# A change to a kernel

A Trainium2 kernel in Tile for eight cores. Each change is traced through the code before it is run; then its result is given, and at the end why.

## The inputs

From the reference program:

~~~python
kernel_name = 'mk_audio_tower_d1_tok_audfeat512_r4_3d3e04'
~~~

The reference program's inputs, by name, type and shape, before any split over the cores:

~~~text
x: bfloat16 [32, 375, 128]
L0_tok_W: bfloat16 [128, 640]
L0_tok_b: bfloat16 [128]
L0_tok_gamma: bfloat16 [128]
L0_tok_beta: bfloat16 [128]
L0_attn_Wqkv: bfloat16 [128, 384]
L0_attn_bqkv: bfloat16 [384]
L0_attn_Wout: bfloat16 [128, 128]
L0_attn_bout: bfloat16 [128]
L0_attn_ln_gamma: bfloat16 [128]
L0_attn_ln_beta: bfloat16 [128]
L0_attn_decay_logits: bfloat16 [8]
L0_ffn_gate_w: bfloat16 [8, 128]
L0_ffn_w1: bfloat16 [8, 128, 128]
L0_ffn_b1: bfloat16 [8, 128]
L0_ffn_w2: bfloat16 [8, 128, 128]
L0_ffn_b2: bfloat16 [8, 128]
L0_ffn_sw1: bfloat16 [128, 128]
L0_ffn_sb1: bfloat16 [128]
L0_ffn_sw2: bfloat16 [128, 128]
L0_ffn_sb2: bfloat16 [128]
~~~

## The kernel

This version passes the check below. Parts that the changes do not touch are left out, as marked.

~~~python
import random
from concourse import mybir
import concourse.bass as bass
from concourse.libnrt import PhysicalAddress, get_dma_mask_from_physical, logical_to_physical_core_id
F32 = mybir.dt.float32
BF = mybir.dt.bfloat16
AF = mybir.ActivationFunctionType
OP = mybir.AluOpType
AX = mybir.AxisListType
ET = mybir.EngineType
NB = 4
T = 371
TP = 384
EPS = 1e-5
def input_shard_spec():
    return {"x": (("core_a", "core_b", "hbm"), None, None)}
class Graph:
    NBANK = 7
    TICK = 3413.0
    def __init__(self):
        self.ops = []
# ... lines 22 to 25 left out
    def op(self, eng, dur, fn, r=(), w=(), ps=(), lat=0, bias=0, alt=(), cols=None, after=()):
        i = len(self.ops)
        deps = set(after)
        for s in tuple(r) + tuple(ps):
            deps.update(self.writers.get(s, ()))
        for s in tuple(w):
            deps.update(self.writers.get(s, ()))
            deps.update(self.readers.get(s, ()))
        for s in r:
            self.readers.setdefault(s, set()).add(i)
        for s in tuple(w) + (tuple(ps) if eng == "PE" else ()):
            self.writers.setdefault(s, set()).add(i)
        for s in ps:
            self.psrefs.setdefault(s, set()).add(i)
        ch = [(eng, dur, fn)] + list(alt)
        self.ops.append(dict(lab=f"{w}{ps}", ch=ch, deps=sorted(deps), ps=tuple(ps), lat=lat, bias=bias, after=after,
                             cols=dur * 1.2 if cols is None else cols))
        return i
    @staticmethod
    def hop(a, b):
        if a == b:
            return 0 if a == "PE" else 130
        if a == "PE":
            return 200
# ... lines 50 to 56 stand in the diff
        for i, o in enumerate(self.ops):
            for d in o["deps"]:
                succ[d].append(i)
        cp = [0.0] * n
        for i in range(n - 1, -1, -1):
# ... lines 62 to 68 stand in the diff
        free = {}
        banks = [0.0] * self.NBANK
        psleft = {s: len(v) for s, v in self.psrefs.items()}
        held = {}
        order, bankof = [], {}
        ticks = {}
        arrive = [None] * n
        while ready:
# ... lines 77 to 80 left out
            for i in ready:
                o = self.ops[i]
                need = [s for s in o["ps"] if s not in held]
                if need and mfree is None:
                    continue
                bt = None
                for c, (eng, dur, fn) in enumerate(o["ch"]):
                    t = free.get(eng, 0.0)
                    for d in o["deps"]:
                        e, de, lat = done[d]
# ... lines 91 to 115 stand in the diff
                ticks[k] = ticks.get(k, 0) + o["cols"]
            for s in o["ps"]:
                if s not in held:
                    k = min((k for k in range(self.NBANK) if k not in taken), key=lambda k: banks[k])
                    held[s] = k
                    taken.add(k)
                    bankof[s] = k
            end = t + dur
            free[eng] = end
            done[i] = (end, eng, o["lat"])
            for s in o["ps"]:
                psleft[s] -= 1
# ... lines 128 to 152 stand in the diff
    out = outs[0]
    V, S, G, P = nc.vector, nc.scalar, nc.gpsimd, nc.tensor
    x = ins["x"]
    g = Graph()
    op = g.op
    with (
        tc.sbuf_pool(name="const", bufs=1) as cp,
        tc.psum_pool(name="ps", bufs=1) as pp,
        tc.tile_pool(name="dr", bufs=1, space=bass.MemoryType.DRAM) as dr,
    ):
        S.preload_act_table_set("natural_log_exp_and_others")
        banks = [pp.tile([128, 512], F32, name=f"bank{k}") for k in range(8)]
        fz = cp.tile([128, 256], BF, name="fz")
        def ps(sym, p, shape, dt=F32):
            ap = banks[g.bank[sym]][:]
            if dt is BF:
                ap = ap.bitcast(BF)
            n = 1
            for d in shape:
                n *= d
            ap = ap[0:p, 0:n]
            if len(shape) == 2:
                ap = ap.rearrange("p (a b) -> p a b", b=shape[1])
            elif len(shape) == 3:
                ap = ap.rearrange("p (a b c) -> p a b c", b=shape[1], c=shape[2])
            return ap
        def sb(name, shape, dt=BF):
            return cp.tile(shape, dt, name=name)
# ... lines 181 to 185 left out
        vecs = sb("vecs", [32, 128])
        wqkv_raw = sb("wqkv_raw", [128, 384])
        wout_raw = sb("wout_raw", [128, 128])
        bvrow = sb("bvrow", [128, 128])
        gam3 = sb("gam3", [128, 128])
        dec_bc = sb("dec_bc", [128, 8])
        w1 = sb("w1", [128, 9, 128])
        w2 = sb("w2", [128, 9, 128])
        b2 = sb("b2", [128, 128])
        ident = sb("ident", [128, 128])
# ... lines 196 to 198 left out
        cmat = sb("cmat", [128, 128])
        bmask = sb("bmask", [128, 8, 17])
        emask = sb("emask", [128, 2], F32)
        sel = sb("sel", [128, 3, 128])
        selg = sb("selg", [128, 3, 128])
        sel9 = sb("sel9", [128, 8, 128])
        tix = sb("tix", [128, 3, 8], F32)
        lbase = sb("lbase", [128, 8], F32)
        lnb = sb("lnb", [128, 8], F32)
        lt0 = sb("lt0", [128, 3, 8], F32)
        LT = sb("LT", [128, 3, 8], F32)
        epst = sb("epst", [128, 3, 8], F32)
        LTb = sb("LTb", [128, 3, 8, 16])
        WT = sb("WT", [128, 5, 128])
        colA = sb("colA", [128, 4], F32)
        cols = sb("cols", [128, 32], F32)
        colk = sb("colk", [128, 1], F32)
# ... lines 216 to 219 left out
        wq = sb("wq", [128, 384])
        rs_ = sb("rs_", [128, 1], F32)
        wz = sb("wz", [128, 128])
        colb = sb("colb", [128, 10])
        gateT = sb("gateT", [128, 8])
        boc = sb("boc", [128, 1], F32)
        w1c = sb("w1c", [128, 9, 128])
        allst = sb("allst", [128, 8, 24], F32)
# ... lines 228 to 230 left out
        ad = sb("ad", [128, 3], F32)
        xv = x[:, :, :].rearrange("b (p j) f -> p b j f", j=3)
        xi = []
        def dma(q, eng, o, i, r=(), w=(), lat=2200, bias=0):
            k = op(q, 400, lambda: eng.dma_start(out=o, in_=i), r=r, w=w, lat=lat, bias=bias,
                   after=() if bias or q != "SP" else tuple(xi))
            if bias and q == "SP":
                xi.append(k)
        with tc.collective(replica_groups=[list(range(8))], shared_outs=[allst[:], land[:]], sems=1 + NB) as cc:
# ... lines 240 to 248 left out
            VS = []
            def vload(a, b, src):
                VS.append(f"vecs{a}")
                dma("SP", nc.sync, vecs[a:b, :], src, r=["vecs"], w=[f"vecs{a}"])
            vload(3, 5, ins["L0_attn_bqkv"][0:256].rearrange("(o c) -> o c", o=2))
            vload(23, 24, row("L0_attn_ln_beta"))
            dma("SP", nc.sync, wqkv_raw[:], ins["L0_attn_Wqkv"][:, :], w=["wqkvr"])
            vload(22, 23, row("L0_attn_bout"))
            vload(14, 22, ins["L0_ffn_gate_w"][:, :])
            dma("SP", nc.sync, bvrow[0:1, :], ins["L0_attn_bqkv"][256:384].rearrange("(o c) -> o c", o=1), r=["bvz"], w=["bvrow"])
            dma("SP", nc.sync, wout_raw[:], ins["L0_attn_Wout"][:, :], w=["woutr"])
            vload(5, 6, row("L0_ffn_sb1"))
            vload(6, 14, ins["L0_ffn_b1"][:, :])
            dma("SP", nc.sync, w1[:, 0:8], ins["L0_ffn_w1"][:, :, :].rearrange("e h f -> h e f"), w=["w1"], lat=4000)
            dma("SP", nc.sync, w1[:, 8], ins["L0_ffn_sw1"][:, :], w=["w1s"])
            dma("SP", nc.sync, w2[:, 0:8], ins["L0_ffn_w2"][:, :, :].rearrange("e f h -> f e h"), w=["w2"], lat=4000)
            dma("SP", nc.sync, w2[:, 8], ins["L0_ffn_sw2"][:, :], w=["w2s"])
            dma("SP", nc.sync, b2[0:8, :], ins["L0_ffn_b2"][:, :], r=["b2z"], w=["b2"])
            dma("SP", nc.sync, b2[8:9, :], row("L0_ffn_sb2"), r=["b2z"], w=["b2s"])
            def mk_ident():
# ... lines 269 to 275 stand in the diff
               w=["gam3"], lat=2500)
            op("DVE", 80, lambda: V.memset(r[:, :, T:TP], 0.0), w=["rpad"])
            op("DVE", 150, lambda: V.memset(ones_row[:], 1.0), w=["ones_row"])
            op("DVE", 20, lambda: V.memset(ocol[:], 1.0 / 128), w=["ocol"])
            op("DVE", 20, lambda: V.memset(epsc[:], EPS), w=["epsc"])
            def mk_mask():
                G.memset(mask01[:], 1.0)
                G.affine_select(out=mask01[:], in_=mask01[:], compare_op=OP.is_ge, fill=0.0, base=0,
                                pattern=[[1, 128]], channel_multiplier=-1)
            op("POOL", 400, mk_mask, w=["mask01"])
            def mk_bmask():
                G.memset(bmask[:], 1.0)
                G.affine_select(out=bmask[:], in_=bmask[:], compare_op=OP.is_ge, fill=0.0, base=0,
                                pattern=[[-16, 8], [0, 17]], channel_multiplier=1)
# ... lines 290 to 317 stand in the diff
                    P.transpose(pw[:, i, :], wt_raw[:, i * 128:(i + 1) * 128], ident[:])
            op("PE", 540, t_w, r=["wt", "ident"], ps=["pw"], bias=20)
            op("DVE", 400, lambda: V.tensor_copy(WT[:], ps("pw", 128, [5, 128], BF)), ps=["pw"], w=["WT"], bias=20)
# ... lines 321 to 353 stand in the diff
                    for j in range(3):
                        P.transpose(px[:, j, 0:125], x_sb[:, b, j, :], ident[0:125, 0:125])
                op("PE", 320, t_x, r=[f"x{b}", "ident"], ps=[f"px{b}"], bias=20)
                def c_x(b=b):
                    o = xT[:, b, :].rearrange("f (p j) -> f p j", j=3)
                    i = ps(f"px{b}", 128, [3, 128], BF)[:, :, 0:125].rearrange("f j p -> f p j")
                    return o, i
                op("ACT", 363, lambda c_x=c_x: S.copy(*c_x()), alt=[("DVE", 455, lambda c_x=c_x: V.tensor_copy(*c_x()))], ps=[f"px{b}"], w=[f"xT{b}"], bias=20)
                def m_x(b=b):
                    ph = ps(f"ph{b}", 128, [T])
                    for i in range(5):
                        P.matmul(ph, WT[:, i, :], xT[:, b, i:i + T], start=(i == 0), stop=(i == 4))
                op("PE", 1545, m_x, r=[f"xT{b}", "WT"], ps=[f"ph{b}"], bias=20)
# ... lines 367 to 372 stand in the diff
                cc.wait_inc(cc.sems[0], 16, acquire=[allst[:]])
            op("POOL", 50, xchg, r=[f"bst{b}" for b in range(NB)], w=["allst"], lat=1100, bias=20)
            op("DVE", 300, lambda: V.bn_aggr(mv[:], allst[:]), r=["allst"], w=["mv"], bias=20)
            op("ACT", 100, lambda: S.activation(gv[:, 3:4], mv[:, 1:2], AF.Ln, bias=epsc[:, 0:1]), r=["mv", "epsc"], w=["gv3"], bias=20)
            op("ACT", 100, lambda: S.activation(gv[:, 2:3], gv[:, 3:4], AF.Exp, scale=-0.5), r=["gv3"], w=["gv2"], bias=20)
            op("DVE", 70, lambda: V.tensor_scalar(gv[:, 1:2], mv[:, 0:1], -1.0, None, OP.mult), r=["mv"], w=["gv1"], bias=20)
            op("DVE", 70, lambda: V.tensor_tensor(ad[:, 0:1], gv[:, 2:3], colA[:, 1:2], OP.mult), r=["gv2", "colA"], w=["ad0"], bias=20)
            op("DVE", 70, lambda: V.scalar_tensor_tensor(ad[:, 1:2], ad[:, 0:1], gv[:, 1:2], colA[:, 2:3], OP.mult, OP.add),
               r=["ad0", "gv1", "colA"], w=["ad"], bias=20)
            op("DVE", 70, lambda: V.tensor_tensor(ad[:, 2:3], ad[:, 1:2], cols[:, 23:24], OP.add), r=["ad", "cols"], w=["ad2"])
            def batch(b):
                bi = NB - 1 - b
                N = lambda s: f"{s}.{b}"
                def t(name, shape, dt=BF):
                    return cp.tile(shape, dt, name=f"{name}_{b}")
                def o(eng, dur, fn, r=(), w=(), ps_=(), lat=0, alt=(), cols=None):
                    glob = {"ad", "cols", "colA", "colk", "ident", "ocol", "sel", "selg", "wq", "LT", "LTb", "epst", "bvrow",
                            "ones_row", "emask", "mask01", "bmask", "wz", "boc", "gateT", "w1c0", "w1c3", "w1c6", "w2", "w2s",
                            "b2", "b2s", "rpad", "ad0", "ad2", "r0", "sel9"}
                    f_ = lambda L: [s if s in glob else N(s) for s in L]
                    op(eng, dur, fn, r=f_(r), w=f_(w), ps=f_(ps_), lat=lat, bias=bi, alt=alt, cols=cols)
                def rstd_ops(src, n, p, name, srcsym):
                    lnv = t(name + "l", [p, n], F32)
                    rr = t(name, [p, n])
                    o("ACT", 96, lambda: S.activation(lnv[:], src, AF.Ln), r=[srcsym], w=[name + "l"])
                    o("ACT", 96, lambda: S.activation(rr[:], lnv[:], AF.Exp, scale=-0.5), r=[name + "l"], w=[name])
                    return rr
                def bcast_ops(rr, rsym, p, sl, slsym, name):
                    rT = t(name + "T", [128, p])
                    o("POOL", 140, lambda: G.memset(rT[:], 0.0), w=[name + "T"])
                    o("PE", 60, lambda: P.transpose(ps(N(name + "t"), 3, [p], BF), rr[:], ident[0:p, 0:p]),
                      r=[rsym, "ident"], ps_=[name + "t"])
                    o("DVE", 131, lambda: V.tensor_copy(rT[0:3], ps(N(name + "t"), 3, [p], BF)), ps_=[name + "t"], w=[name + "T"])
# ... lines 406 to 411 left out
                def meanvar_ops(src, srcq, w, name, s1, s2):
                    ss = t(name + "s", [w, 3], F32)
                    ve = t(name + "v", [w, 3], F32)
                    def f():
                        pst = ps(N(name), w, [3, 2])
                        for j in range(3):
                            P.matmul(pst[:, j, 0:1], src[:, j * w:(j + 1) * w], ocol[:], start=True, stop=True)
                            P.matmul(pst[:, j, 1:2], srcq[:, j * w:(j + 1) * w], ocol[:], start=True, stop=True)
                    o("PE", 180, f, r=[s1, s2, "ocol"], ps_=[name], cols=6)
                    o("ACT", 75, lambda: S.activation(ss[:], ps(N(name), w, [3, 2])[:, :, 0], AF.Square), ps_=[name], w=[name + "s"])
                    o("DVE", 75, lambda: V.scalar_tensor_tensor(ve[:], ps(N(name), w, [3, 2])[:, :, 1], EPS, ss[:], OP.add, OP.subtract),
# ... lines 423 to 425 left out
                hr = t("hr", [128, 372])
                hq = t("hq", [128, TP])
                xh = t("xh", [128, TP])
                big1 = t("big1", [128, 9 * 372])
                E2 = big1[:, 0:2 * TP].rearrange("p (w t) -> p w t", w=2)
                Rk = big1[:, 2 * TP:3 * TP]
                Em = big1[:, 3 * TP:5 * TP].rearrange("p (w t) -> p w t", w=2)
                h1 = big1[:].rearrange("p (e t) -> p e t", e=9)
                f = t("f", [128, 2, TP])
# ... lines 435 to 440 stand in the diff
                vp = t("vp", [128, 3, 8, 17])
                o("DVE", 85, lambda: V.tensor_copy(vp[:, :, :, 16], LT[:]), r=["LT"], w=["vp1"])
                o("DVE", 290, lambda: V.tensor_scalar(h[:], r[:, b, :], ad[:, 0:1], ad[:, 1:2], OP.mult, OP.add),
# ... lines 444 to 450 stand in the diff
                o("DVE", 470, lambda: V.tensor_tensor(xh[:], prs(), h[:], OP.mult), r=["h"], ps_=["b1"], w=["xh"])
                for w in (1, 0):
                    pn = f"pqk{w}"
                    o("PE", 320, lambda w=w, pn=pn: P.matmul(ps(N(pn), 128, [TP]), wq[:, w * 128:(w + 1) * 128], xh[:],
                                                            start=True, stop=True), r=["xh", "wq"], ps_=[pn])
                    o("ACT", 464, lambda w=w, pn=pn: S.activation(E2[:, w, :], ps(N(pn), 128, [TP]), AF.Exp,
                                                                  bias=cols[:, 3 + w:4 + w]), r=["cols"], ps_=[pn], w=[f"E{w}"])
                    o("DVE", 170, lambda w=w: V.tensor_scalar(Em[:, w, :], E2[:, w, :], 1.0, None, OP.min),
                      r=[f"E{w}"], w=[f"Em{w}"])
                    if w == 1:
                        o("ACT", 464, lambda w=w, pn=pn: S.activation(Rk, ps(N(pn), 128, [TP]), AF.Relu,
                                                                      bias=cols[:, 3 + w:4 + w]), r=["cols"], ps_=[pn], w=["Rk"])
                        o("POOL", 864, lambda: G.tensor_tensor(f[:, 1, :], Em[:, 1, :], Rk, OP.add), r=["Em1", "Rk"], w=["f1"],
                          alt=[("DVE", 270, lambda: V.tensor_tensor(f[:, 1, :], Em[:, 1, :], Rk, OP.add))])
                    else:
                        o("DVE", 530, lambda w=w, pn=pn: V.scalar_tensor_tensor(f[:, 0, :], ps(N(pn), 128, [TP]), colk[:, 0:1],
                                                                               Em[:, 0, :], OP.add, OP.max),
                          r=["Em0", "colk"], ps_=[pn], w=["f0"])
                def mm_v():
                    pvv = ps(N("pvv"), 128, [3, 128])
                    for j in range(3):
                        P.matmul(pvv[:, j, :], xh[:, j * 128:(j + 1) * 128], wq[:, 256:384], start=True, stop=False)
                        P.matmul(pvv[:, j, :], ones_row[:], bvrow[:], start=False, stop=True)
                o("PE", 660, mm_v, r=["xh", "wq", "ones_row", "bvrow"], ps_=["pvv"])
                o("DVE", 470, lambda: V.tensor_tensor(vp[:, :, :, 0:16],
                                                      ps(N("pvv"), 128, [3, 128]).rearrange("p j (h f) -> p j h f", f=16),
# ... lines 477 to 483 stand in the diff
                        P.transpose(pkt[:, j, :], f[:, 1, j * 128:(j + 1) * 128], ident[:])
                o("PE", 214, t_k, r=["f1", "ident"], ps_=["pkt"])
                o("ACT", 264, lambda: S.copy(kt[:], ps(N("pkt"), 128, [2, 128], BF)), ps_=["pkt"], w=["kt"],
                  alt=[("DVE", 330, lambda: V.tensor_copy(kt[:], ps(N("pkt"), 128, [2, 128], BF)))])
                def mm_s():
                    pS = ps(N("pS"), 128, [2, 136])
                    v0 = vp[:, 0].rearrange("p h f -> p (h f)")
                    v1 = vp[:, 1].rearrange("p h f -> p (h f)")
                    P.matmul(pS[:, 0, :], kt[:, 0, :], v0, start=True, stop=True)
                    P.matmul(pS[:, 1, :], kt[:, 0, :], v0, start=True, stop=False)
                    P.matmul(pS[:, 1, :], kt[:, 1, :], v1, start=False, stop=True)
                o("PE", 330, mm_s, r=["kt", "vp", "vp1"], ps_=["pS"])
                o("DVE", 350, lambda: V.tensor_tensor(Sb[:], ps(N("pS"), 128, [2, 136]),
                                                      bmask[:].rearrange("p h f -> p (h f)").unsqueeze(1).to_broadcast([128, 2, 136]),
                                                      OP.mult), r=["bmask"], ps_=["pS"], w=["Sb"])
                for i, js in ((0, (0, 1)), (2, (0, 1)), (1, (0, 1)), (3, (0, 1)), (0, (2,)), (2, (2,)), (1, (2,)), (3, (2,))):
                    nj = len(js)
                    pn = f"pA{i}{js[0]}"
                    def mm_a(i=i, js=js, nj=nj, pn=pn):
                        pA = ps(N(pn), 128, [nj, 2, 128])
                        for k, j in enumerate(js):
                            P.matmul(pA[:, k], f[32 * i:32 * i + 32, 1, j * 128:(j + 1) * 128],
                                     qm[32 * i:32 * i + 32, :, j * 128:(j + 1) * 128], start=True, stop=True,
                                     tile_position=(32 * i, 0))
                    o("PE", 215 * nj, mm_a, r=["f1", "qm0", "qm1"], ps_=[pn], cols=64 * nj)
# ... lines 509 to 524 stand in the diff
                        if j:
                            P.matmul(po[:, j].rearrange("p h f -> p (h f)"), f[:, 0, j * 128:(j + 1) * 128], Sb[:, j - 1, :],
                                     start=True, stop=False, skip_group_check=True)
                        for hd in range(8):
                            P.matmul(po[:, j, hd, :], A[:, hd // 2, j, hd % 2, :], vp[:, j, hd, :],
                                     start=(j == 0), stop=True, skip_group_check=True)
                    o("PE", 300, mm_o, r=[f"A{j}{i}" for i in range(4)] + ["vp", "vp1", "f0"] + (["Sb"] if j else []), ps_=["po"])
# ... lines 532 to 535 left out
                o("DVE", 95, lambda: V.tensor_tensor(den[:], pov()[:, :, :, 16], epst[:], OP.add), r=["epst"], ps_=["po"], w=["den"])
                o("DVE", 220, lambda: V.reciprocal(rec[:], den[:]), r=["den"], w=["rec"])
                o("DVE", 470, lambda: V.tensor_tensor(on[:], pov()[:, :, :, 0:16], rec[:].unsqueeze(3).to_broadcast([128, 3, 8, 16]),
                                                      OP.mult), r=["rec"], ps_=["po"], w=["on"])
                oT = t("oT", [128, TP])
                def t_o():
                    pot = ps(N("pot"), 128, [3, 128], BF)
                    for j in range(3):
                        P.transpose(pot[:, j, :], on[:, j].rearrange("p h f -> p (h f)"), ident[:])
                o("PE", 320, t_o, r=["on", "ident"], ps_=["pot"])
                o("ACT", 371, lambda: S.copy(oT[:], ps(N("pot"), 128, [3 * 128], BF)), ps_=["pot"], w=["oT"],
                  alt=[("DVE", 465, lambda: V.tensor_copy(oT[:], ps(N("pot"), 128, [3 * 128], BF)))])
                zs = t("zs", [128, 372])
                zq = t("zq", [128, 372])
                o("PE", 310, lambda: P.matmul(ps(N("pzz"), 128, [372]), wz[:], oT[:, 0:372], start=True, stop=True),
                  r=["wz", "oT"], ps_=["pzz"])
                o("ACT", 454, lambda: S.activation(zs[:], ps(N("pzz"), 128, [372]), AF.Identity, bias=boc[:, 0:1]),
# ... lines 553 to 559 stand in the diff
                        P.matmul(pzv[:, j:j + 1], zq[:, j * 124:(j + 1) * 124], ocol[:], start=True, stop=True)
                o("PE", 90, mm_zv, r=["zq", "ocol"], ps_=["pzv"])
                zv = t("zv", [124, 3], F32)
                o("DVE", 75, lambda: V.tensor_scalar(zv[:], ps(N("pzv"), 124, [3]), EPS, None, OP.add), ps_=["pzv"], w=["zv"])
                rz = rstd_ops(zv[:], 3, 124, "rz", "zv")
                prz = bcast_ops(rz, "rz", 124, selg, "selg", "b2c")
                t1 = t("t1", [128, 372])
# ... lines 567 to 577 stand in the diff
                x2 = t("x2", [128, 372])
                o("DVE", 460, lambda: V.tensor_tensor(x2[:], pr2(), h2[:], OP.mult), r=["h2"], ps_=["b3"], w=["x2"])
                def mm_g():
                    pg = ps(N("pg"), 124, [3, 8])
                    for j in range(3):
                        P.matmul(pg[:, j, :], x2[:, j * 124:(j + 1) * 124], gateT[:], start=True, stop=True)
                o("PE", 90, mm_g, r=["x2", "gateT"], ps_=["pg"])
                m8 = t("m8", [124, 3, 8], F32)
                dl = t("dl", [124, 3, 8], F32)
                ge = t("ge", [124, 3, 8], F32)
                ex = t("ex", [124, 3, 8], F32)
                em = t("em", [124, 3, 8], F32)
                zz = t("zz", [124, 2, 3], F32)
                dn = t("dn", [124, 3], F32)
                rd = t("rd", [124, 3], F32)
# ... lines 593 to 599 stand in the diff
                for j in range(3):
                    o("DVE", 73, lambda j=j: V.max(out=m8[:, j, :], in_=pgv()[:, j, :]), ps_=["pg"], w=[f"m8{j}"])
                ms = ["m80", "m81", "m82"]
                o("DVE", 94, lambda: V.tensor_tensor(dl[:], pgv(), m8[:, :, 0:1].to_broadcast([124, 3, 8]), OP.subtract),
                  r=ms, ps_=["pg"], w=["dl"])
                o("ACT", 113, lambda: S.activation(ex[:], dl[:], AF.Exp), r=["dl"], w=["ex"])
                o("DVE", 94, lambda: V.tensor_tensor(ge[:], pgv(), m8[:, :, 1:2].to_broadcast([124, 3, 8]), OP.is_ge),
                  r=ms, ps_=["pg"], w=["ge"])
                o("DVE", 94, lambda: V.tensor_tensor(em[:], ge[:], ex[:], OP.mult), r=["ge", "ex"], w=["em"])
                o("DVE", 94, lambda: V.tensor_reduce(out=zz[:, 0], in_=ex[:], op=OP.add, axis=AX.X), r=["ex"], w=["zz0"])
                o("DVE", 94, lambda: V.tensor_reduce(out=zz[:, 1], in_=em[:], op=OP.add, axis=AX.X), r=["em"], w=["zz1"])
                o("DVE", 72, lambda: V.scalar_tensor_tensor(dn[:], zz[:, 0], 1e-20, zz[:, 1], OP.mult, OP.add), r=["zz0", "zz1"], w=["dn"])
                o("DVE", 88, lambda: V.reciprocal(rd[:], dn[:]), r=["dn"], w=["rd"])
                o("DVE", 94, lambda: V.tensor_tensor(cw[:, :, 0:8], em[:], rd[:].unsqueeze(2).to_broadcast([124, 3, 8]), OP.mult),
                  r=["em", "rd"], w=["cw"])
                def t_c():
                    pct = ps(N("pct"), 9, [3, 124], BF)
                    for j in range(3):
                        P.transpose(pct[:, j, :], cw[:, j, :], ident[0:124, 0:124])
                o("PE", 320, t_c, r=["cw", "ident"], ps_=["pct"])
                o("ACT", 361, lambda: S.copy(cT[0:9], ps(N("pct"), 9, [372], BF)), ps_=["pct"], w=["cT"],
                  alt=[("DVE", 455, lambda: V.tensor_copy(cT[0:9], ps(N("pct"), 9, [372], BF)))])
# ... lines 622 to 628 left out
                for e in (8, 0, 1, 2, 3, 4, 5, 6, 7):
                    pn = f"pz{e}"
                    o("PE", 310, lambda e=e, pn=pn: P.matmul(ps(N(pn), 128, [372]), w1c[:, e, :], x2[:], start=True, stop=True),
                      r=["x2", "w1c0", "w1c3", "w1c6"], ps_=[pn])
                    o("ACT", 454, lambda e=e, pn=pn: S.activation(h1[:, e, :], ps(N(pn), 128, [372]), AF.Relu,
                                                                  bias=cols[:, 6 + e:7 + e] if e < 8 else cols[:, 5:6]),
                      r=["cols"], ps_=[pn], w=[f"h1{e}"],
                      alt=[("DVE", 520, lambda e=e, pn=pn: V.tensor_scalar(h1[:, e, :], ps(N(pn), 128, [372]),
                                                                           cols[:, 6 + e:7 + e] if e < 8 else cols[:, 5:6], 0.0,
                                                                           OP.add, OP.max))])
                if b != NB - 1:
                    for e in range(0, 8, 2):
                        hcf = lambda en, e=e: en.tensor_tensor(hc[:, e:e + 2, :], h1[:, e:e + 2, :], C[:, e:e + 2, :], OP.mult)
                        o("DVE", 456, lambda hcf=hcf: hcf(V), r=[f"h1{e}", f"h1{e + 1}", f"C{e // 4}"], w=[f"hc{e}"],
                          alt=[("POOL", 1545, lambda hcf=hcf: hcf(G))])
                else:
                    for e in range(8):
                        pn = f"pC{e}"
                        o("PE", 310, lambda e=e, pn=pn: P.matmul(ps(N(pn), 128, [372]), sel9[:, e, :], cT[:], start=True, stop=True),
                          r=["cT", "sel9"], ps_=[pn])
                        o("DVE", 455, lambda e=e, pn=pn: V.tensor_tensor(hc[:, e, :], ps(N(pn), 128, [372]), h1[:, e, :], OP.mult),
                          r=[f"h1{e}"], ps_=[pn], w=[f"hc{e}"])
                tv = lambda ap: ap.rearrange("p (t j) -> p j t", j=3)
                def py1():
                    py = ps(N("py"), 124, [3, 128])
# ... lines 654 to 660 left out
                        py = ps(N("py"), 124, [3, 128])
# ... lines 662 to 693 left out
            V.memset(fz[:], 0.0)
            filler = lambda: P.matmul(banks[7][:, 0:256], fz[:, 0:128], fz[:], start=True, stop=True)
            for b in range(NB):
                g.op("PE", 0, lambda: None, r=[f"r{b}"], w=[f"r.{b}"])
                batch(b)
            for b in range(NB):
# ... lines 700 to 704 stand in the diff
~~~

## The check

Each version is built for the chip and then run in the instruction-level simulator with its race detector on. The run must end, and the outputs must be finite and agree with the reference within bounds. A version can fail by a data race, a semaphore race, a deadlock, NaN or inf, wrong values, a read of memory that it has not written, or a refusal by the build. The simulator fills memory that was never written with NaN and refuses most reads of bytes that still belong to an earlier tile. Tile gives a tile its slot at its first write; tiles of one tag take their slots in the order in which the code first writes them, while other ready work may be reordered; a deadlock over slots is found when the kernel is built.

## Change 1, to the kernel above

~~~diff
--- before.py
+++ after.py
@@ -50,7 +50,7 @@
         if b == "PE":
             return 175
         return 150
-    def schedule(self, gain, win, seed=0, jitter=0.0):
+    def schedule(self, gain, win, load=1.0, seed=0, jitter=0.0):
         rng = random.Random(seed)
         n = len(self.ops)
         succ = [[] for _ in range(n)]
@@ -62,7 +62,7 @@
             o = self.ops[i]
             cp[i] = o["ch"][0][1] * (0.6 if o["ch"][0][0] == "PE" else 1.0) + max(
                 [(o["lat"] or self.hop(o["ch"][0][0], self.ops[s]["ch"][0][0])) + cp[s] for s in succ[i]], default=0)
-        pri = [cp[i] + gain * self.ops[i]["bias"] + rng.uniform(-jitter, jitter) for i in range(n)]
+        pri = [cp[i] + (1e6 if self.ops[i]["bias"] >= 20 else gain * self.ops[i]["bias"]) + rng.uniform(-jitter, jitter) for i in range(n)]
         left = [len(o["deps"]) for o in self.ops]
         ready = {i for i in range(n) if not left[i]}
         done = [None] * n
@@ -91,25 +91,16 @@
                         t = max(t, e + (0 if d in o["after"] else lat or self.hop(de, eng)))
                     if need:
                         t = max(t, mfree)
-                    if bt is None or t + dur < bt[0]:
-                        bt = (t + dur, t, c)
+                    cost = t + dur * (load if eng == "DVE" else 1.0)
+                    if bt is None or cost < bt[0]:
+                        bt = (cost, t, c)
                 cand.append((bt[1], i, bt[2]))
             assert cand, "psum deadlock"
             tmin = min(c[0] for c in cand)
             t, i, c = max((c for c in cand if c[0] <= tmin + win), key=lambda c: pri[c[1]])
             o = self.ops[i]
             eng, dur, fn = o["ch"][c]
-            fill = 0
             if eng == "PE":
-                f0 = free.get("PE", 0.0)
-                while True:
-                    k = int(f0 // self.TICK)
-                    fd = 256 / (1.95 if ticks.get(k - 1, 0) >= 3060 else 1.2)
-                    if f0 + fd + 60 > t or ticks.get(k, 0) > 3300:
-                        break
-                    fill += 1
-                    f0 += fd
-                    ticks[int(f0 // self.TICK)] = ticks.get(int(f0 // self.TICK), 0) + 256
                 if ticks.get(int(t // self.TICK) - 1, 0) >= 3060:
                     dur = dur * 0.62
                 k = int((t + dur) // self.TICK)
@@ -128,25 +119,23 @@
                 if not psleft[s]:
                     banks[held.pop(s)] = end + (175 if eng != "PE" else 0)
             ready.discard(i)
-            order.append((t, i, c, fill))
+            order.append((t, i, c))
             for s in succ[i]:
                 left[s] -= 1
                 if not left[s]:
                     ready.add(s)
         assert len(order) == n
         return max(d[0] for d in done), order, bankof
-    def emit(self, trials, filler):
+    def emit(self, trials):
         best = None
         for tr in trials:
             res = self.schedule(*tr)
             if best is None or res[0] < best[0]:
                 best = res
         self.bank = best[2]
-        for t, i, c, fill in best[1]:
-            for _ in range(fill):
-                filler()
+        for t, i, c in best[1]:
             ret = self.ops[i]["ch"][c][2]()
-            print("EMIT", int(t), int(self.ops[i]["ch"][c][1]), self.ops[i]["ch"][c][0], fill, getattr(getattr(ret, "ins", ret), "name", None), self.ops[i]["lab"])
+            print("EMIT", int(t), int(self.ops[i]["ch"][c][1]), self.ops[i]["ch"][c][0], 0, getattr(getattr(ret, "ins", ret), "name", None), self.ops[i]["lab"])
         print("PRED", best[0]); return best[0]
 def kernel(tc, ins, outs):
     nc = tc.nc
@@ -269,7 +258,7 @@
                 G.memset(ident[:], 1.0)
                 G.affine_select(out=ident[:], in_=ident[:], compare_op=OP.is_equal, fill=0.0, base=0,
                                 pattern=[[1, 128]], channel_multiplier=-1)
-            op("POOL", 400, mk_ident, w=["ident"])
+            op("POOL", 2390, mk_ident, w=["ident"])
             op("POOL", 600, lambda: G.dma_start(out=dec_bc[:], in_=ins["L0_attn_decay_logits"][:].partition_broadcast(128)),
                w=["dec"], lat=2500)
             op("POOL", 600, lambda: G.dma_start(out=gam3[:], in_=ins["L0_attn_ln_gamma"][:].partition_broadcast(128)),
@@ -290,28 +279,9 @@
                 G.affine_select(out=bmask[:], in_=bmask[:], compare_op=OP.is_ge, fill=0.0, base=15,
                                 pattern=[[16, 8], [0, 17]], channel_multiplier=-1)
             op("POOL", 750, mk_bmask, w=["bmask"])
-            def mk_emask():
-                for w in range(2):
-                    V.tensor_reduce(out=emask[:, w:w + 1], in_=bmask[:, w:8:2, 0:1].rearrange("p h o -> p o h"),
-                                    op=OP.add, axis=AX.X)
-            op("DVE", 150, mk_emask, r=["bmask", "bst0"], w=["emask"])
             op("DVE", 110, lambda: V.tensor_scalar(cmat[:], ident[:], -1.0 / 128, None, OP.add), r=["ident"], w=["cmat"])
             op("DVE", 470, lambda: V.tensor_copy(sel[:], ident[:, 0:3].unsqueeze(2).to_broadcast([128, 3, 128])),
-               r=["ident", "bst0"], w=["sel"])
-            op("POOL", 2000, lambda: G.tensor_copy(sel9[:], ident[:, 0:8].unsqueeze(2).to_broadcast([128, 8, 128])),
-               r=["ident", "allst"], w=["sel9"])
-            op("DVE", 280, lambda: V.tensor_tensor(selg[:], sel[:], gam3[:].unsqueeze(1).to_broadcast([128, 3, 128]), OP.mult),
-               r=["sel", "gam3"], w=["selg"])
-            op("POOL", 110, lambda: G.iota(tix[:], pattern=[[128, 3], [0, 8]], base=0, channel_multiplier=1,
-                                           allow_small_or_imprecise_dtypes=True), w=["tix"])
-            op("ACT", 100, lambda: S.activation(lbase[:], dec_bc[:], AF.Exp, scale=-1.0), r=["dec", "bst0"], w=["lbase"])
-            op("ACT", 100, lambda: S.activation(lnb[:], lbase[:], AF.Ln, bias=1.0), r=["lbase"], w=["lnb"])
-            op("DVE", 100, lambda: V.tensor_tensor(lt0[:], tix[:], lnb[:].unsqueeze(1).to_broadcast([128, 3, 8]), OP.mult),
-               r=["tix", "lnb"], w=["lt0"])
-            op("ACT", 110, lambda: S.activation(LT[:], lt0[:], AF.Exp), r=["lt0"], w=["LT"])
-            op("DVE", 85, lambda: V.tensor_scalar(epst[:], LT[:], 4.0 * EPS, None, OP.mult), r=["LT"], w=["epst"])
-            op("DVE", 280, lambda: V.tensor_copy(LTb[:], LT[:].unsqueeze(3).to_broadcast([128, 3, 8, 16])),
-               r=["LT"], w=["LTb"])
+               r=["ident"], w=["sel"])
             def t_w():
                 pw = ps("pw", 128, [5, 128], BF)
                 for i in range(5):
@@ -321,33 +291,6 @@
             op("PE", 30, lambda: P.transpose(ps("pva", 128, [4], BF)[:, 0:3], vecA[:], ident[0:3, 0:3]),
                r=["vecA0", "vecA1", "vecA2", "ident"], ps=["pva"])
             op("DVE", 80, lambda: V.tensor_copy(colA[:, 0:3], ps("pva", 128, [4], BF)[:, 0:3]), ps=["pva"], w=["colA"])
-            op("PE", 30, lambda: P.transpose(ps("pv", 128, [32], BF), vecs[:], ident[0:32, 0:32]),
-               r=VS + ["ident", "r1"], ps=["pv"])
-            op("DVE", 100, lambda: V.tensor_copy(cols[:], ps("pv", 128, [32], BF)), ps=["pv"], w=["cols"])
-            op("DVE", 70, lambda: V.tensor_scalar(colk[:], cols[:, 3:4], 1.0, None, OP.add), r=["cols"], w=["colk"])
-            op("PE", 160, lambda: P.matmul(ps("pq", 128, [384]), cmat[:], wqkv_raw[:], start=True, stop=True),
-               r=["cmat", "wqkvr", "r2"], ps=["pq"])
-            op("ACT", 371, lambda: S.copy(wq[:], ps("pq", 128, [384])), ps=["pq"], w=["wq"], alt=[("DVE", 465, lambda: V.tensor_copy(wq[:], ps("pq", 128, [384])))])
-            def mk_wz():
-                V.tensor_reduce(out=rs_[:], in_=wout_raw[:], op=OP.add, axis=AX.X)
-                V.tensor_scalar(rs_[:], rs_[:], 1.0 / 128, None, OP.mult)
-                V.tensor_scalar(wz[:], wout_raw[:], rs_[:, 0:1], None, OP.subtract)
-            op("DVE", 550, mk_wz, r=["woutr", "bst1"], w=["wz"])
-            op("DVE", 80, lambda: V.tensor_copy(colb[:, 0:9], cols[:, 14:23]), r=["cols"], w=["colb"])
-            op("PE", 30, lambda: P.matmul(ps("pgc", 128, [9]), cmat[:], colb[:, 0:9], start=True, stop=True),
-               r=["cmat", "colb"], ps=["pgc"])
-            def cp_g():
-                V.tensor_copy(gateT[:], ps("pgc", 128, [9])[:, 0:8])
-                V.tensor_copy(boc[:], ps("pgc", 128, [9])[:, 8:9])
-            op("DVE", 150, cp_g, ps=["pgc"], w=["gateT", "boc"])
-            for e in range(0, 9, 3):
-                def mm_w1(e=e):
-                    P.matmul(ps(f"pw1{e}", 128, [384]), cmat[:], w1[:, e:e + 3, :].rearrange("p e f -> p (e f)"),
-                             start=True, stop=True)
-                op("PE", 160, mm_w1, r=["w1", "w1s", "cmat", "r3"], ps=[f"pw1{e}"])
-                op("ACT", 371, lambda e=e: S.copy(w1c[:, e:e + 3, :].rearrange("p e f -> p (e f)"), ps(f"pw1{e}", 128, [384])),
-                   ps=[f"pw1{e}"], w=[f"w1c{e}"], alt=[("DVE", 465, lambda e=e: V.tensor_copy(
-                       w1c[:, e:e + 3, :].rearrange("p e f -> p (e f)"), ps(f"pw1{e}", 128, [384])))])
             for b in range(NB):
                 def t_x(b=b):
                     px = ps(f"px{b}", 128, [3, 128], BF)
@@ -367,6 +310,55 @@
                 op("ACT", 453, lambda b=b: S.activation(r[:, b, 0:T], ps(f"ph{b}", 128, [T]), AF.Relu, bias=colA[:, 0:1]),
                    r=["colA"], ps=[f"ph{b}"], w=[f"r{b}"], bias=20)
                 op("DVE", 455, lambda b=b: V.bn_stats(bst[:, b, :], r[:, b, 0:T]), r=[f"r{b}"], w=[f"bst{b}"], bias=20)
+            last = len(g.ops) - 1
+            def lop(*a, **k):
+                op(*a, after=(last,), **k)
+            def mk_emask():
+                for w in range(2):
+                    V.tensor_reduce(out=emask[:, w:w + 1], in_=bmask[:, w:8:2, 0:1].rearrange("p h o -> p o h"),
+                                    op=OP.add, axis=AX.X)
+            lop("DVE", 150, mk_emask, r=["bmask"], w=["emask"])
+            lop("POOL", 2000, lambda: G.tensor_copy(sel9[:], ident[:, 0:8].unsqueeze(2).to_broadcast([128, 8, 128])),
+               r=["ident"], w=["sel9"])
+            lop("DVE", 280, lambda: V.tensor_tensor(selg[:], sel[:], gam3[:].unsqueeze(1).to_broadcast([128, 3, 128]), OP.mult),
+               r=["sel", "gam3"], w=["selg"])
+            lop("POOL", 110, lambda: G.iota(tix[:], pattern=[[128, 3], [0, 8]], base=0, channel_multiplier=1,
+                                           allow_small_or_imprecise_dtypes=True), w=["tix"])
+            lop("ACT", 100, lambda: S.activation(lbase[:], dec_bc[:], AF.Exp, scale=-1.0), r=["dec"], w=["lbase"])
+            lop("ACT", 100, lambda: S.activation(lnb[:], lbase[:], AF.Ln, bias=1.0), r=["lbase"], w=["lnb"])
+            lop("DVE", 100, lambda: V.tensor_tensor(lt0[:], tix[:], lnb[:].unsqueeze(1).to_broadcast([128, 3, 8]), OP.mult),
+               r=["tix", "lnb"], w=["lt0"])
+            lop("ACT", 110, lambda: S.activation(LT[:], lt0[:], AF.Exp), r=["lt0"], w=["LT"])
+            lop("DVE", 85, lambda: V.tensor_scalar(epst[:], LT[:], 4.0 * EPS, None, OP.mult), r=["LT"], w=["epst"])
+            lop("DVE", 280, lambda: V.tensor_copy(LTb[:], LT[:].unsqueeze(3).to_broadcast([128, 3, 8, 16])),
+               r=["LT"], w=["LTb"])
+            lop("PE", 30, lambda: P.transpose(ps("pv", 128, [32], BF), vecs[:], ident[0:32, 0:32]),
+               r=VS + ["ident"], ps=["pv"])
+            lop("DVE", 100, lambda: V.tensor_copy(cols[:], ps("pv", 128, [32], BF)), ps=["pv"], w=["cols"])
+            lop("DVE", 70, lambda: V.tensor_scalar(colk[:], cols[:, 3:4], 1.0, None, OP.add), r=["cols"], w=["colk"])
+            lop("PE", 160, lambda: P.matmul(ps("pq", 128, [384]), cmat[:], wqkv_raw[:], start=True, stop=True),
+               r=["cmat", "wqkvr"], ps=["pq"])
+            lop("ACT", 371, lambda: S.copy(wq[:], ps("pq", 128, [384])), ps=["pq"], w=["wq"], alt=[("DVE", 465, lambda: V.tensor_copy(wq[:], ps("pq", 128, [384])))])
+            def mk_wz():
+                V.tensor_reduce(out=rs_[:], in_=wout_raw[:], op=OP.add, axis=AX.X)
+                V.tensor_scalar(rs_[:], rs_[:], 1.0 / 128, None, OP.mult)
+                V.tensor_scalar(wz[:], wout_raw[:], rs_[:, 0:1], None, OP.subtract)
+            lop("DVE", 550, mk_wz, r=["woutr"], w=["wz"])
+            lop("DVE", 80, lambda: V.tensor_copy(colb[:, 0:9], cols[:, 14:23]), r=["cols"], w=["colb"])
+            lop("PE", 30, lambda: P.matmul(ps("pgc", 128, [9]), cmat[:], colb[:, 0:9], start=True, stop=True),
+               r=["cmat", "colb"], ps=["pgc"])
+            def cp_g():
+                V.tensor_copy(gateT[:], ps("pgc", 128, [9])[:, 0:8])
+                V.tensor_copy(boc[:], ps("pgc", 128, [9])[:, 8:9])
+            lop("DVE", 150, cp_g, ps=["pgc"], w=["gateT", "boc"])
+            for e in range(0, 9, 3):
+                def mm_w1(e=e):
+                    P.matmul(ps(f"pw1{e}", 128, [384]), cmat[:], w1[:, e:e + 3, :].rearrange("p e f -> p (e f)"),
+                             start=True, stop=True)
+                lop("PE", 160, mm_w1, r=["w1", "w1s", "cmat"], ps=[f"pw1{e}"])
+                lop("ACT", 371, lambda e=e: S.copy(w1c[:, e:e + 3, :].rearrange("p e f -> p (e f)"), ps(f"pw1{e}", 128, [384])),
+                   ps=[f"pw1{e}"], w=[f"w1c{e}"], alt=[("DVE", 465, lambda e=e: V.tensor_copy(
+                       w1c[:, e:e + 3, :].rearrange("p e f -> p (e f)"), ps(f"pw1{e}", 128, [384])))])
             def xchg():
                 cc.remote_dma_broadcast_einops(allst[:], bst[:].rearrange("p b f -> p (b f)"), remote_sem=cc.sems[0],
                                                repeat="R p f -> S p R f")
@@ -435,6 +427,7 @@
                 qm = t("qm", [128, 2, TP])
                 kt = t("kt", [128, 2, 128])
                 Sb = t("Sb", [128, 2, 136])
+                big3 = t("big3", [128, 8 * 372])
                 big2 = t("big2", [128, 3 * 4 * 2 * 128])
                 A = big2[:].rearrange("p (i j w t) -> p i j w t", j=3, i=4, w=2)
                 hc = big2[:, 0:8 * 372].rearrange("p (e t) -> p e t", e=8)
@@ -444,7 +437,8 @@
                   r=["ad", "ad0", "r", "rpad"], w=["h"],
                   alt=[("ACT", 510, lambda: S.activation(h[:], r[:, b, :], AF.Identity, scale=ad[:, 0:1], bias=ad[:, 1:2]))])
                 o("DVE", 270, lambda: V.tensor_tensor(hq[:], h[:], h[:], OP.mult), r=["h"], w=["hq"],
-                  alt=[("ACT", 415, lambda: S.activation(hq[:], h[:], AF.Square))])
+                  alt=[("ACT", 415, lambda: S.activation(hq[:], h[:], AF.Square)),
+                       ("POOL", 860, lambda: G.tensor_tensor(hq[:], h[:], h[:], OP.mult))])
                 ve = meanvar_ops(h, hq, 128, "l1", "h", "hq")
                 rs1 = rstd_ops(ve, 3, 128, "rs1", "l1v")
                 prs = bcast_ops(rs1, "rs1", 128, sel, "sel", "b1")
@@ -477,7 +471,8 @@
                                                       LTb[:], OP.mult), r=["LTb"], ps_=["pvv"], w=["vp"])
                 for w in range(2):
                     o("DVE", 229, lambda w=w: V.tensor_scalar(qm[:, w, :], f[:, 0, :], emask[:, w:w + 1], None, OP.mult),
-                      r=["f0", "emask"], w=[f"qm{w}"])
+                      r=["f0", "emask"], w=[f"qm{w}"],
+                      alt=[("ACT", 510, lambda w=w: S.activation(qm[:, w, :], f[:, 0, :], AF.Copy, scale=emask[:, w:w + 1]))])
                 def t_k():
                     pkt = ps(N("pkt"), 128, [2, 128], BF)
                     for j in range(2):
@@ -509,16 +504,17 @@
                     mk = mask01[:].unsqueeze(1).to_broadcast([128, 2 * nj, 128])
                     Ao = A[:, i, js[0]:js[0] + nj].rearrange("p j w t -> p (j w) t")
                     An = [f"A{j}{i}" for j in js]
-                    if i < 2:
+                    if i < 1:
                         o("DVE", 65 + 267 * nj, lambda Ao=Ao, pn=pn, mk=mk, nj=nj: V.tensor_tensor(
                             Ao, ps(N(pn), 128, [2 * nj, 128]), mk, OP.mult), r=["mask01"], ps_=[pn], w=An)
                     else:
-                        at = t(f"at{i}{js[0]}", [128, 2 * nj, 128])
-                        o("ACT", 51 + 214 * nj, lambda at=at, pn=pn, nj=nj: S.copy(at[:], ps(N(pn), 128, [2 * nj, 128])),
+                        ao = (i - 1) * 768 + js[0] * 256
+                        at = big3[:, ao:ao + 256 * nj].rearrange("p (k t) -> p k t", t=128)
+                        o("ACT", 51 + 214 * nj, lambda at=at, pn=pn, nj=nj: S.copy(at, ps(N(pn), 128, [2 * nj, 128])),
                           ps_=[pn], w=["at" + pn])
-                        o("POOL", 90 + 530 * nj, lambda at=at, Ao=Ao, mk=mk: G.tensor_tensor(Ao, at[:], mk, OP.mult),
+                        o("POOL", 90 + 530 * nj, lambda at=at, Ao=Ao, mk=mk: G.tensor_tensor(Ao, at, mk, OP.mult),
                           r=["mask01", "at" + pn], w=An,
-                          alt=[("DVE", 65 + 135 * nj, lambda at=at, Ao=Ao, mk=mk: V.tensor_tensor(Ao, at[:], mk, OP.mult))])
+                          alt=[("DVE", 65 + 135 * nj, lambda at=at, Ao=Ao, mk=mk: V.tensor_tensor(Ao, at, mk, OP.mult))])
                 for j in range(3):
                     def mm_o(j=j):
                         po = ps(N("po"), 128, [24, 17]).rearrange("p (j h) f -> p j h f", h=8)
@@ -553,7 +549,8 @@
                   r=["boc"], ps_=["pzz"], w=["zs"],
                   alt=[("DVE", 520, lambda: V.tensor_scalar(zs[:], ps(N("pzz"), 128, [372]), boc[:, 0:1], None, OP.add))])
                 o("DVE", 263, lambda: V.tensor_tensor(zq[:], zs[:], zs[:], OP.mult), r=["zs"], w=["zq"],
-                  alt=[("ACT", 405, lambda: S.activation(zq[:], zs[:], AF.Square))])
+                  alt=[("ACT", 405, lambda: S.activation(zq[:], zs[:], AF.Square)),
+                       ("POOL", 860, lambda: G.tensor_tensor(zq[:], zs[:], zs[:], OP.mult))])
                 def mm_zv():
                     pzv = ps(N("pzv"), 124, [3])
                     for j in range(3):
@@ -567,11 +564,14 @@
                 h2 = t("h2", [128, 372])
                 h2q = t("h2q", [128, 372])
                 o("DVE", 286, lambda: V.tensor_scalar(hr[:], r[:, b, 0:372], ad[:, 0:1], ad[:, 2:3], OP.mult, OP.add),
-                  r=["ad2", "ad0", "r", "rpad"], w=["hr"])
+                  r=["ad2", "ad0", "r", "rpad"], w=["hr"],
+                  alt=[("ACT", 510, lambda: S.activation(hr[:], r[:, b, 0:372], AF.Identity, scale=ad[:, 0:1], bias=ad[:, 2:3]))])
                 o("DVE", 460, lambda: V.tensor_tensor(t1[:], prz(), zs[:], OP.mult), r=["zs"], ps_=["b2c"], w=["t1"])
-                o("DVE", 263, lambda: V.tensor_tensor(h2[:], t1[:], hr[:], OP.add), r=["t1", "hr"], w=["h2"])
+                o("DVE", 263, lambda: V.tensor_tensor(h2[:], t1[:], hr[:], OP.add), r=["t1", "hr"], w=["h2"],
+                  alt=[("POOL", 860, lambda: G.tensor_tensor(h2[:], t1[:], hr[:], OP.add))])
                 o("DVE", 263, lambda: V.tensor_tensor(h2q[:], h2[:], h2[:], OP.mult), r=["h2"], w=["h2q"],
-                  alt=[("ACT", 405, lambda: S.activation(h2q[:], h2[:], AF.Square))])
+                  alt=[("ACT", 405, lambda: S.activation(h2q[:], h2[:], AF.Square)),
+                       ("POOL", 860, lambda: G.tensor_tensor(h2q[:], h2[:], h2[:], OP.mult))])
                 ve2 = meanvar_ops(h2, h2q, 124, "l2", "h2", "h2q")
                 r2 = rstd_ops(ve2, 3, 124, "r2", "l2v")
                 pr2 = bcast_ops(r2, "r2", 124, sel, "sel", "b3")
@@ -593,7 +593,7 @@
                 cw = t("cw", [124, 3, 9])
                 cT = t("cT", [128, 372])
                 o("POOL", 400, lambda: G.memset(cT[:], 0.0), w=["cT"])
-                C = t("C", [128, 8, 372])
+                C = big3[:].rearrange("p (e t) -> p e t", e=8)
                 cdr = dr.tile([8, 372], BF, name=f"cdr_{b}")
                 o("DVE", 35, lambda: V.memset(cw[:], 1.0), r=["r"], w=["cw"])
                 pgv = lambda: ps(N("pg"), 124, [3, 8])
@@ -700,5 +700,6 @@
                 op("SP", 1200, lambda b=b: recv(b), r=[f"sent.{b}"] + [f"C1.{k}" for k in range(NB - 1)], w=[f"done.{b}"], bias=-9)
             for _ in range(10):
                 filler()
-            trials = [(gn, wn) for gn in (0, 1000, 2000, 4000, 6000, 8000, 12000) for wn in (20, 60, 150)]
-            pred = g.emit(trials, filler)
+            trials = [(gn, wn, ld) for gn in (0, 1000, 2000, 4000, 6000, 8000, 12000) for wn in (20, 60, 150)
+                      for ld in (1.0, 1.5, 2.0)]
+            pred = g.emit(trials)
~~~

### Trace

1. Hunks in order.
 - `schedule` gains `load`; `pri` becomes 1e6 for bias of 20 or more; the alternative choice uses `cost`; the filler counting goes.
 - `emit` drops `filler`; order entries become triples.
 - `mk_ident` gets a new duration number.
 - The emask/sel9/selg/tix/LT/epst/LTb block is removed early; `sel` loses `bst0`.
 - The pv/cols/wq/wz/gateT/w1c block is removed early. Both blocks return as `lop` after the `bst` loop.
 - `big3` [128, 2976] BF is added per batch; it holds `at` pieces and `C`.
 - `hq`, `zq`, `h2`, `h2q` get POOL alternatives; `qm` and `hr` get ACT ones.
 - `if i < 2` becomes `if i < 1`.
 - The trials become triples.

2. Argument plumbing. `res = self.schedule(*tr)` gets `(gn, wn, ld)`, which lands on `gain, win, load`. `order.append((t, i, c))` meets `for t, i, c in best[1]`. `bt = (cost, t, c)` keeps the start in `bt[1]` and the choice in `bt[2]`, as `cand.append((bt[1], i, bt[2]))` needs. `ticks` is still created and updated for PE. `filler` is still defined and called ten times before `emit`; it reads `fz` after `V.memset(fz[:], 0.0)` and writes `banks[7]`, outside `NBANK = 7`. Nothing here is left dangling.

3. `lop` passes `after=(last,)` with r, w, ps, alt in `k`; no call passes `after` twice. `last` is taken before any lop, so it is the `bn_stats` op of b=3. `deps = set(after)` makes each lop emitted after it. No cycle is formed: the ops up to `last` do not depend on lops, since deps are only earlier indices.

4. Does any op read a moved symbol before its writer is registered? `deps` come from `self.writers` at call time, so a reader registered early could be emitted before its writer and meet NaN. Ops between the old and new place: cmat and sel read ident; `t_w` reads wt and ident; the WT copy reads pw; the pva transpose reads vecA and ident; the colA copy reads pva; `t_x` reads x and ident; `c_x` reads px; `m_x` reads xT and WT; the Relu reads ph and colA; `bn_stats` reads r. WT, colA, ident, cmat and sel stay early. `cols` is first needed by `ad2`, after the moved block; emask, LT, wq, wz, gateT, w1c, sel9 and selg are read in `batch`, later still. Inside the block: lbase, lnb, lt0, LT, epst, LTb in order; pv, cols, colk, colb, pgc in order. Closed by position.

5. Terms that left the `r=` lists: `bst0`, `bst1`, `allst`, `r1`, `r2`, `r3`. None names bytes those ops read: sel reads ident, `mk_wz` reads wout_raw (`woutr` kept), the w1 matmul reads w1 and cmat (kept), sel9 reads ident. They were only emission hints; Tile takes real edges from tile accesses.

6. Can the scheduler hit `assert cand, "psum deadlock"` in some trial? Two of the symbols that stay held while another bank is needed: `po` is held after j=0 and j=1 while j=2 needs `pA{i}2`; `py` similarly while later experts need `pz`. Taking one of these two per batch gives 4 of 7 banks, leaving 3 for pA or pz, whose evacuations need only existing operands. Part of the py code is left out, so its bank use is taken only from the names printed.

7. In batch 3, `pC{e}` is evacuated by an op that needs `h1{e}`, hence `pz{e}`. Seven pC banks with no pz issued would stop. But pz needs only x2 and w1c, while pC needs cT, which follows pg, m8, the softmax chain, cw and pct, all after x2. When both are ready on PE, pz{e} for e<8 has the longer critical path (it passes through the 454 Relu, then the same hc), so `max(..., key=pri)` takes it first. sel9 now comes only after the `bn_stats` op of b=3, and the cT gate stays. A late `pz8` would cost no pC its h1. A low possibility, not a certainty.

8. `big3` regions. `ao = (i - 1) * 768 + js[0] * 256`, length 256·nj. i=1, (0,1): 0–511; i=1, (2,): 512–767; i=2, (0,1): 768–1279; i=3, (2,): 1536+512=2048 to 2303. All disjoint and below 2976. Shape: nj=2 gives k=4, nj=1 gives k=2, equal to `ps(..., [2*nj, 128])`, to `Ao` and to `mk`. `at` is now an AP, and the `at[:]` uses became `at`.

9. `C` overlays `at`: can C be emitted before the last `at` read? They carry different symbols. C follows cT, cw, pg, x2, h2, t1, zs, oT, on, and `on` reads po. All three `mm_o` list `A{j}0..3`, whose writers are the ops that read `at`. So every at read is emitted before any C write. The DMA filling C is left out; the `cdr_` tile and `C0`/`C1` symbols show its role. At run time both are one tile, `big3`, and Tile adds the WAR wait on the Pool or Vector reader. For b=3 hc comes from pC without C, so unwritten C bytes are not read there by printed lines.

10. Space: per batch the at tiles were 2·(1024+512)=3072 B plus C 5952 B; big3 is 5952 B. It shrinks.

11. Does i=1 change numbers? Before, PSUM times mask to bf16; now a bf16 copy, then times 0 or 1. Rounding once and multiplying by 0/1 gives the same finite result.

12. New engine operands. POOL `hq`, `zq`, `h2`, `h2q` read and write SBUF bf16 tiles only, so the ban on GpSimd in PSUM stated by the Trainium skill's PSUM page is respected; `at` is copied out by ACT first. Consecutive Pool instructions are no barrier between the Q7 cores, but h2 and h2q are same-tile dependencies for which Tile makes semaphores, and they read the same partitions.

13. `hr` on ACT: Identity with `scale=ad[:, 0:1], bias=ad[:, 2:3]`, fp32 [128,1], the form of the existing `h` alternative; deps `ad2`, `ad0` are listed. `qm` on ACT: `AF.Copy, scale=emask[:, w:w + 1]`, fp32 [128,1], no bias tensor. Is a pointer scale with Copy legal? The ScalarE page describes scale as an immediate or per-partition pointer, and puts copy in every table set, so the preloaded log/exp set serves it. The skill mentions special operand handling for Copy without a ban on scale. A small residue.

14. Exchange: `xchg` on POOL may queue behind sel9, since an `after` edge has zero hop. sel9 waits on no peer, so this is delay only. Receives keep `r=[sent..., C1...]`, and the order of emission follows that on each core alike.

15. Weighing. No certain fault appears. Remaining possibilities: the Copy with pointer scale, and a trial meeting the bank assertion. The riskiest new access is C over `at` in big3, closed by `r=[f"A{j}{i}" for i in range(4)] + ...` on `mm_o` plus Tile's tracking of one tile. The forecast is that it passes.

Verdict before the run: it passes the check (chance of passing: 85 in 100).

### Result

The version passed the check.

## Why change 1 passed

A near version read memory that it had not written, or went out of bounds:

~~~text
concourse.bass_interp.WorkerFailure: Worker process crashed during simulation: 1 (exit code 1), 2 (exit code 1), 4 (exit code 1), 5 (exit code 1), 6 (exit code 1), 7 (exit code 1), 8 (exit code 1)
Worker 1 raised RuntimeError: Attempt to read data for sbuf tensor cols_143 (id: 38) accessed memory that's uninitialized
(The other workers' errors are in this exception's `raised`, and on stderr.)
~~~

From that version to this one:

~~~diff
--- before.py
+++ after.py
@@ -314,17 +314,4 @@
             def lop(*a, **k):
                 op(*a, after=(last,), **k)
-            def xchg():
-                cc.remote_dma_broadcast_einops(allst[:], bst[:].rearrange("p b f -> p (b f)"), remote_sem=cc.sems[0],
-                                               repeat="R p f -> S p R f")
-                cc.wait_inc(cc.sems[0], 16, acquire=[allst[:]])
-            op("POOL", 50, xchg, r=[f"bst{b}" for b in range(NB)], w=["allst"], lat=1100, bias=20)
-            op("DVE", 300, lambda: V.bn_aggr(mv[:], allst[:]), r=["allst"], w=["mv"], bias=20)
-            op("ACT", 100, lambda: S.activation(gv[:, 3:4], mv[:, 1:2], AF.Ln, bias=epsc[:, 0:1]), r=["mv", "epsc"], w=["gv3"], bias=20)
-            op("ACT", 100, lambda: S.activation(gv[:, 2:3], gv[:, 3:4], AF.Exp, scale=-0.5), r=["gv3"], w=["gv2"], bias=20)
-            op("DVE", 70, lambda: V.tensor_scalar(gv[:, 1:2], mv[:, 0:1], -1.0, None, OP.mult), r=["mv"], w=["gv1"], bias=20)
-            op("DVE", 70, lambda: V.tensor_tensor(ad[:, 0:1], gv[:, 2:3], colA[:, 1:2], OP.mult), r=["gv2", "colA"], w=["ad0"], bias=20)
-            op("DVE", 70, lambda: V.scalar_tensor_tensor(ad[:, 1:2], ad[:, 0:1], gv[:, 1:2], colA[:, 2:3], OP.mult, OP.add),
-               r=["ad0", "gv1", "colA"], w=["ad"], bias=20)
-            op("DVE", 70, lambda: V.tensor_tensor(ad[:, 2:3], ad[:, 1:2], cols[:, 23:24], OP.add), r=["ad", "cols"], w=["ad2"])
             def mk_emask():
                 for w in range(2):
@@ -373,4 +360,17 @@
                    ps=[f"pw1{e}"], w=[f"w1c{e}"], alt=[("DVE", 465, lambda e=e: V.tensor_copy(
                        w1c[:, e:e + 3, :].rearrange("p e f -> p (e f)"), ps(f"pw1{e}", 128, [384])))])
+            def xchg():
+                cc.remote_dma_broadcast_einops(allst[:], bst[:].rearrange("p b f -> p (b f)"), remote_sem=cc.sems[0],
+                                               repeat="R p f -> S p R f")
+                cc.wait_inc(cc.sems[0], 16, acquire=[allst[:]])
+            op("POOL", 50, xchg, r=[f"bst{b}" for b in range(NB)], w=["allst"], lat=1100, bias=20)
+            op("DVE", 300, lambda: V.bn_aggr(mv[:], allst[:]), r=["allst"], w=["mv"], bias=20)
+            op("ACT", 100, lambda: S.activation(gv[:, 3:4], mv[:, 1:2], AF.Ln, bias=epsc[:, 0:1]), r=["mv", "epsc"], w=["gv3"], bias=20)
+            op("ACT", 100, lambda: S.activation(gv[:, 2:3], gv[:, 3:4], AF.Exp, scale=-0.5), r=["gv3"], w=["gv2"], bias=20)
+            op("DVE", 70, lambda: V.tensor_scalar(gv[:, 1:2], mv[:, 0:1], -1.0, None, OP.mult), r=["mv"], w=["gv1"], bias=20)
+            op("DVE", 70, lambda: V.tensor_tensor(ad[:, 0:1], gv[:, 2:3], colA[:, 1:2], OP.mult), r=["gv2", "colA"], w=["ad0"], bias=20)
+            op("DVE", 70, lambda: V.scalar_tensor_tensor(ad[:, 1:2], ad[:, 0:1], gv[:, 1:2], colA[:, 2:3], OP.mult, OP.add),
+               r=["ad0", "gv1", "colA"], w=["ad"], bias=20)
+            op("DVE", 70, lambda: V.tensor_tensor(ad[:, 2:3], ad[:, 1:2], cols[:, 23:24], OP.add), r=["ad", "cols"], w=["ad2"])
             def batch(b):
                 bi = NB - 1 - b
~~~

The easiest break is list position. In `op`, `deps.update(self.writers.get(s, ()))` sees only writers registered by earlier calls, and `emit` issues ops in the resulting order. A reader registered before its writer therefore gets no edge on it. For a symbol read through `r=` and written through `w=`, the later writer takes an edge on the reader instead, through `deps.update(self.readers.get(s, ()))`, so the reader is always emitted first. This rule comes from the code.

The change moves the writers of `cols` into the `lop` block. `ad2` reads `cols[:, 23:24]` with `r=["ad", "cols"]`. In the passing version the whole exchange block, ending in `ad2`, stands after the `lop` block, so the `V.tensor_copy(cols[:], ...)` with `w=["cols"]` is already registered and `ad2` depends on it.

The near version has the same lines with the exchange block before the lops. There `self.writers` holds no `"cols"` when `ad2` is registered, and the copy into `cols`, registered later, depends on `ad2` as a reader. So `ad2` is emitted first in every trial, and Tile then has no earlier write to wait for. Its run stopped with "Attempt to read data for sbuf tensor cols_143 (id: 38) accessed memory that's uninitialized". The message names the tensor but not the reader. The code singles out `ad2`, since the other printed readers (`colk`, `colb`, the batch ops) are registered after the writer in both versions. Apart from its own results, the rest of the exchange block reads `bst`, `colA` and `epsc`, which are written before the lops in either order.

The trace in hindsight. The forecast was right. Step 4 decided it: it states that dependencies are taken at call time and that "`cols` is first needed by `ad2`, after the moved block", which is exactly what separates the two versions. Its "meet NaN" is false for this case: the near run raised an uninitialized-read error on `cols_143`. Its "could be emitted before its writer" is too weak for `cols`, since the writer's edge on earlier readers forces that order.

The pass settles the bank assertion doubted in steps 6 and 7 for the trials run, and shows that the build and simulator accept `AF.Copy` with a pointer scale (step 13), if the chosen schedule took that alternative. Which alternatives it took is not printed, and the chip is not run.

Step 6's "4 of 7 banks" was a guess resting partly on left-out lines. Step 9's order of `C` after `cT` also rests on left-out lines. Its "whose writers are the ops that read `at`" is false for i=0, whose writer reads PSUM directly; the conclusion stands, because every `at` read belongs to i=1 to 3.

To carry over. When setup ops move later in a list scheduler that takes dependencies from writers registered so far, check for every moved symbol that each reader is still registered after its writer, including single-column reads such as `cols[:, 23:24]` in `ad2`.
